# A change to a kernel

A Trainium2 kernel in raw Bass. Each change is traced through the code before it is run; then its result is given, and at the end why.

## The inputs

From the reference program:

~~~python
kernel_name = 'mk_flamingo_gated_d4_seqx_r4_7f114c'
~~~

The reference program's inputs, by name, type and shape:

~~~text
x: float32 [8, 512, 256]
ctx_1024: float32 [8, 512, 256]
itok_BxS2_0_2047: int32 [8, 512]
mask_BxS2_ik0: int32 [8, 512]
g_xattn: float32 [4]
g_ffn: float32 [4]
L0_xattn_Wq: float32 [256, 256]
L0_xattn_bq: float32 [256]
L0_xattn_Wk: float32 [256, 256]
L0_xattn_bk: float32 [256]
L0_xattn_Wv: float32 [256, 256]
L0_xattn_bv: float32 [256]
L0_xattn_Er: float32 [512, 16]
L0_ffn_w_gate: float32 [768, 256]
L0_ffn_w_up: float32 [768, 256]
L0_ffn_w_down: float32 [256, 768]
L1_xattn_Wq: float32 [256, 256]
L1_xattn_Wkv: float32 [256, 512]
L1_xattn_Wproj: float32 [256, 256]
L1_xattn_bproj: float32 [256]
L1_ffn_router_w: float32 [16, 256]
L1_ffn_correction_bias: float32 [16]
L1_ffn_gate_w: float32 [16, 256, 64]
L1_ffn_up_w: float32 [16, 256, 64]
L1_ffn_down_w: float32 [16, 64, 256]
L1_ffn_shared_gate_w: float32 [512, 256]
L1_ffn_shared_up_w: float32 [512, 256]
L1_ffn_shared_down_w: float32 [256, 512]
L2_xattn_igate_w: float32 [8, 768]
L2_xattn_igate_b: float32 [8]
L2_xattn_fgate_w: float32 [8, 768]
L2_xattn_fgate_b: float32 [8]
L2_xattn_ln_scale: float32 [256]
L2_ffn_wqkv: float32 [2, 256, 1536]
L2_ffn_q_scale: float32 [2, 64]
L2_ffn_k_scale: float32 [2, 64]
L2_ffn_wo: float32 [2, 512, 256]
L2_ffn_ln_g: float32 [2, 256]
L2_ffn_ln_b: float32 [2, 256]
L2_ffn_w1: float32 [2, 256, 1364]
L2_ffn_b1: float32 [2, 1364]
L2_ffn_w2: float32 [2, 682, 256]
L2_ffn_b2: float32 [2, 256]
L3_xattn_Wq: float32 [256, 256]
L3_xattn_bq: float32 [256]
L3_xattn_Wk: float32 [256, 256]
L3_xattn_bk: float32 [256]
L3_xattn_Wv: float32 [256, 256]
L3_xattn_bv: float32 [256]
L3_xattn_Wo: float32 [256, 256]
L3_xattn_bo: float32 [256]
L3_ffn_router_prob: float32 [4, 512, 4]
L3_ffn_norm_w: float32 [256]
L3_ffn_norm_b: float32 [256]
L3_ffn_q_w: float32 [256, 256]
L3_ffn_q_b: float32 [256]
L3_ffn_k_w: float32 [256, 256]
L3_ffn_k_b: float32 [256]
L3_ffn_v_w: float32 [256, 256]
L3_ffn_v_b: float32 [256]
L3_ffn_o_w: float32 [256, 256]
L3_ffn_o_b: float32 [256]
~~~

## The kernel

This version passes the check below. Parts that the changes do not touch are left out, as marked.

~~~python
from contextlib import ExitStack, contextmanager
import concourse.bass as bass
from concourse import mybir
STAGES = (0, 1, 2, 3, 4, 5, 6, 7)
F32 = mybir.dt.float32
BF16 = mybir.dt.bfloat16
F32R = mybir.dt.float32r
ALU = mybir.AluOpType
ACT = mybir.ActivationFunctionType
AX = mybir.AxisListType
P = 128
NB = 8
S = 512
D = 256
NT = S // P
TT = NB * NT
KT = D // P
TOK = NB * S
BIG = 1.0e30
LN_EPS = 1e-5
ds = bass.ds
TERMS = ((1, 1), (1, 2), (2, 1), (1, 3), (3, 1), (2, 2))
def alone(eng):
    eng.nop(nofuse=True)
class Chain:
    def __init__(self, eng, sem):
        self.eng, self.sem, self.base, self.n = eng, sem, 0, 0
    def at(self, base):
        self.base, self.n = base, 0
    def mark(self, ins):
        ins.then_inc(self.sem, 1)
        self.n += 1
        return self.n
    def wait(self, n=None):
        self.eng.wait_ge(self.sem, self.base + (self.n if n is None else n))
# ... lines 36 to 38 left out
    def done(self, k):
        assert self.n == k, (self.n, k)
@contextmanager
def phase(nc, name, sems):
    with ExitStack() as ctx:
        got = {s: nc.alloc_semaphore(f"{name}_{s}") for s in sems.split()}
        def sb(what, shape, dt=F32):
            return ctx.enter_context(nc.sbuf_tensor(f"{name}_{what}", shape, dt))
        def ps(what, shape, dt=F32):
            return ctx.enter_context(nc.psum_tensor(f"{name}_{what}", shape, dt))
        yield got, sb, ps
    nc.clear_and_free_semaphores(list(got.values()))
    nc.all_engine_barrier()
def w_view(w):
    return w.rearrange("(k p) n -> p k n", p=P)
def constants(nc, G, a):
    with phase(nc, "const", "loaded cast done") as (s, sb, ps):
        masks32 = sb("masks32", [P, 3, P])
        graw = sb("graw", [P, 8])
        with nc.Block() as block:
            @block.sync
            def _(sp):
                sp.dma_start(G.X[:, :, :], a["x"].rearrange("b (t p) d -> p (b t) d", p=P)).then_inc(s["loaded"], 16)
                sp.dma_start(G.ident[:, :], a["c_ident"]).then_inc(s["loaded"], 16)
                sp.dma_start(masks32[:, :, :], a["c_masks"].rearrange("m p c -> p m c")).then_inc(s["loaded"], 16)
                sp.dma_start(graw[:, 0:4], a["g_xattn"].unsqueeze(0).broadcast_to([P, 4])).then_inc(s["loaded"], 16)
                sp.dma_start(graw[:, 4:8], a["g_ffn"].unsqueeze(0).broadcast_to([P, 4])).then_inc(s["loaded"], 16)
            @block.scalar
            def _(act):
                act.wait_ge(s["loaded"], 80)
                nc.scalar.activation(G.gate[:, :], graw[:, :], ACT.Tanh).then_inc(s["done"], 1)
            @block.vector
# ... lines 71 to 76 stand in the diff
def store(nc, G, a):
    with phase(nc, "store", "stored") as (s, sb, ps):
        with nc.Block() as block:
            @block.sync
            def _(sp):
                sp.dma_start(a["out"].rearrange("b (t p) d -> p (b t) d", p=P), G.X[:, :, :]).then_inc(s["stored"], 16)
                sp.wait_ge(s["stored"], 16)
def qkv(nc, G, name, src, jobs, weights, vjob, ctx=None, affine=None, tile_k=None, nlog=0):
    nj = len(jobs)
    scaled = sorted({(j[3], j[4]) for j in jobs if j[3] and j[4] != 1.0})
    with phase(nc, name, "w c0 c1 c_free stats rstd xn xn_free xt_ps xt_ps_free xt xt_free "
               "job job_free q32 q32_free parts parts_st0 parts_st1 v v_free v_sb v_st0 v_st1 dvc poolc actc") as (s, sb, ps):
# ... lines 89 to 92 left out
        st = sb("st", [P, NT, 6])
# ... lines 94 to 98 left out
        parts = sb("parts", [P, 2, 3, S], BF16)
# ... lines 100 to 107 left out
        with nc.Block() as block:
            @block.sync
            def _(sp):
                for c in ("parts_st0", "parts_st1", "v_st0", "v_st1"):
                    sp.sem_inc(s[c], 16)
                for k, (view, shape) in weights.items():
                    sp.dma_start(W[k][tuple(slice(None) for _ in shape)], view).then_inc(s["w"], 16)
                def load(b, p):
                    if ctx is not None:
                        sp.wait_ge(s["c_free"], b + 1)
                        sp.dma_start(cT[:, p], ctx.rearrange("(k p) t -> p k t", p=P)[:, :, ds(b * S, S)]).then_inc(s[f"c{p}"], 16)
                def save(b, p):
                    for j, (wn, blk, sc, bias, scale, dst, row) in enumerate(jobs):
                        sp.wait_ge(s["parts"], b * nj + j + 1)
                        alone(sp)
                        sp.dma_start(dst.rearrange("r f t -> f r t")[row:row + P, :, ds(b * S, S)],
                                     parts[:, j % 2]).then_inc(s[f"parts_st{j % 2}"], 16)
# ... lines 125 to 152 left out
            def _(dve):
                ch = Chain(dve, s["dvc"])
                dve.sem_inc(s["q32_free"], 2)
                def rows(b, p, before):
                    ch.at(before)
                    for t in range(NT):
                        last = nc.vector.bn_stats(st[:, t, :], src[:, ds(b * NT + t, 1), :].rearrange("p o d -> p (o d)"))
                    ch.link(last)
                    alone(dve)
                    for t in range(NT):
                        last = nc.vector.bn_aggr(mv[:, p, t, :], st[:, t, :])
                    last.then_inc(s["stats"], 1)
                    dve.wait_ge(s["rstd"], b + 1)
                    dve.wait_ge(s["xn_free"], b + 1)
                    for t in range(NT):
                        last = nc.vector.tensor_scalar(xn[:, p, t, :], src[:, ds(b * NT + t, 1), :].rearrange("p o d -> p (o d)"),
                                                       mv[:, p, t, 0:1], rstd[:, p, t:t + 1], ALU.subtract, ALU.mult)
                    last.then_inc(s["xn"], 1)
                def split(b, before):
                    ch.at(before)
                    for j in range(nj):
                        dve.wait_ge(s["q32"], b * nj + j + 1)
                        q = q32[:, j % 2, :]
                        k = (nj + 1 - j % 2) // 2
                        dve.wait_ge(s[f"parts_st{j % 2}"], b * (16 * k) + 16 * (j // 2) + 16)
                        ch.link(nc.vector.tensor_copy(parts[:, j % 2, 0, :], q))
                        ch.link(nc.vector.tensor_tensor(r1[:, :], q, parts[:, j % 2, 0, :], ALU.subtract))
                        ch.link(nc.vector.tensor_copy(parts[:, j % 2, 1, :], r1[:, :]))
                        ch.link(nc.vector.tensor_tensor(r2[:, :], r1[:, :], parts[:, j % 2, 1, :], ALU.subtract))
                        ch.link(nc.vector.tensor_copy(parts[:, j % 2, 2, :], r2[:, :]))
                        dve.sem_inc(s["parts"], 1)
                        dve.sem_inc(s["q32_free"], 1)
# ... lines 185 to 234 left out
            def _(pe):
# ... lines 236 to 239 left out
                with pe.Fori(0, NB // 2) as it:
                    for p in range(2):
# ... lines 242 to 255 left out
                        order = list(enumerate(jobs))
                        for j, (wn, blk, sc, bias, scale, dst, row) in order:
# ... lines 258 to 262 left out
                            if tile_k:
                                for t in range(NT):
                                    ks = tile_k(t)
# ... lines 266 to 274 left out
                        for v in range(NVB):
                            pe.wait_ge(s["v_free"], b * NVB + v + 1)
                            for t in range(v * VT, (v + 1) * VT):
                                o = vps[:, v % 2, (t % VT) * VW:(t % VT + 1) * VW]
                                ks = tile_k(t) if tile_k else [(k, P) for k in range(KT)]
# ... lines 280 to 288 left out
def attention(nc, G, name, qs, ks, vs, H, DH, blocks, masks, odst, sums, rel=None):
    NC = max(1, 6 * DH // P + (6 * DH % P > 0)) if DH < 64 else 3
    TPC = 6 // NC
    KR = TPC * DH
    HD, VW = H * DH, DH + 1
    GH = 4
    NG = H // GH
# ... lines 296 to 301 left out
    UW = WMAX if windowed else S
    nload = 13
    with phase(nc, name, "in0 in1 loaded qk_free vh vones rel0 rel1 score least expo turned cp_dve cp_act pv "
               "o_free o_st0 o_st1") as (s, sb, ps):
        Q = sb("Q", [P, 2, NC, H, S], BF16)
        K = sb("K", [P, 2, NC, H, S], BF16)
        V = sb("V", [P, 2, NT, HD])
# ... lines 309 to 311 left out
        nmax = sb("nmax", [P, 2, NT])
# ... lines 313 to 354 left out
        def copied(u):
            lo, hi = blocks(u.t)
            src = tps[:, u.t % 2, 0:width[u.t]]
# ... lines 358 to 360 left out
            dst = expT[:, u.slot % 2, :].rearrange("p (k q) -> p k q", q=UW)[:, lo:hi, u.t * P:(u.t + 1) * P]
            return dst, src.rearrange("p (k q) -> p k q", q=P)
        with nc.Block() as block:
# ... lines 364 to 380 left out
            def _(sp):
                for i in range(2):
                    sp.sem_inc(s[f"o_st{i}"], 32)
                def load(n, slot):
                    if rel is None:
                        return
                    sp.wait_ge(s["least"], n * NT + NT)
                    alone(sp)
                    for t in range(NT):
                        w = width[t]
                        row = rel[t][ds(n, 1), P - 1:]
                        skewed = bass.AP(row.tensor, row.offset, [[w - 1, P], [1, w]])
                        sp.dma_start(relsb[:, slot % 2, OFF[t]:OFF[t] + w], skewed).then_inc(s[f"rel{slot % 2}"], 16)
# ... lines 394 to 423 left out
            def _(pe):
                pe.sem_inc(s["qk_free"], 2)
                def scores(u):
                    if u.first:
                        pe.wait_ge(s["loaded"], u.it * 2 + u.p + 1)
                    wait(pe, "expo", u.n * NT + u.t - 3)
                    lo, hi = blocks(u.t)
                    o = sps[:, u.t, 0:width[u.t]]
                    for i, (kb, m) in enumerate(masks(u.t)):
                        nc.tensor.matmul(o[:, (kb - lo) * P:(kb - lo + 1) * P], G.identb[:, :], G.masks[:, m, :],
                                         start=i == 0, stop=False, skip_group_check=True)
                    for c in range(NC):
                        last = nc.tensor.matmul(o, Q[0:KR, u.p, c, ds(u.h, 1), u.t * P:(u.t + 1) * P].rearrange("p o t -> p (o t)"),
                                                K[0:KR, u.p, c, ds(u.h, 1), lo * P:hi * P].rearrange("p o t -> p (o t)"),
                                                start=False, stop=c == NC - 1, skip_group_check=True)
                    last.then_inc(s["score"], 1)
# ... lines 440 to 466 left out
            def _(dve):
                dve.sem_inc(s["o_free"], 2)
# ... lines 469 to 471 left out
                def values(p, h, slot):
                    nc.vector.tensor_copy(Vh[:, slot, :, 0:DH], V[:, p, :, ds(h * DH, DH)]).then_inc(s["vh"], 1)
                def step(at):
# ... lines 475 to 479 left out
                    if rel is not None:
                        alone(dve)
                        nc.vector.tensor_tensor_reduce(out=summed[:, u.t, 0:w], in0=sps[:, u.t, 0:w],
                                                       in1=relsb[:, u.slot % 2, OFF[u.t]:OFF[u.t] + w], scale=1.0, scalar=3.0e38,
                                                       op0=ALU.add, op1=ALU.min, accum_out=nmax[:, u.slot % 2, u.t:u.t + 1]).then_inc(s["least"], 1)
                    else:
                        nc.vector.tensor_reduce(nmax[:, u.slot % 2, u.t:u.t + 1], sps[:, u.t, 0:w], AX.X, ALU.max, negate=True).then_inc(s["least"], 1)
                    u = at(TURN)
                    if u and u.t % 2 == 0:
                        dve.wait_ge(s["turned"], u.n * NT + u.t + 1)
                        nc.vector.tensor_copy(*copied(u)).then_inc(s["cp_dve"], 1)
                def head(at, t, g):
# ... lines 492 to 498 left out
                    if t == NT - 1:
                        if u.slot % 2 == 0:
                            dve.wait_ge(s[f"o_st{u.slot // 2}"], g * 32 + 32)
                        dve.wait_ge(s["pv"], u.n + 1)
                        alone(dve)
                        nc.vector.tensor_copy(osb[:, u.slot, :], ops[:, u.slot % 2, :]).then_inc(s["o_free"], 1)
# ... lines 505 to 508 left out
            def _(act):
                def step(at):
                    u = at(EXPO)
                    if u:
# ... lines 513 to 515 left out
                        nc.scalar.activation(prob[:, u.t, 0:w], source, ACT.Exp, scale=1.0 if rel is None else -1.0,
                                             bias=nmax[:, u.slot % 2, u.t:u.t + 1]).then_inc(s["expo"], 1)
                    u = at(TURN)
                    if u and u.t % 2:
                        act.wait_ge(s["turned"], u.n * NT + u.t + 1)
                        nc.scalar.copy(*copied(u)).then_inc(s["cp_act"], 1)
                walk(act, step, lambda at, t, g: None)
def split_qkv(nc, G, name, src, jobs, weights, vjob, ctx=None, affine=None, tile_k=None):
    nj = len(jobs)
    scaled = sorted({(j[0], j[4]) for j in jobs if j[4] != 1.0} | {(j[3], j[4]) for j in jobs if j[3] and j[4] != 1.0})
    vw, vsrc, vb, vdst, H, DH = vjob
    VT = NT // 2
    with phase(nc, name, "w ws c0 c1 c_free stats rstd xn xn_free xt_ps xt_ps_free xt xt_free "
               "job job_free hi lo v v_free v_sb ones st0 st1 st2 st3 v_st0 v_st1 dvc poolc") as (s, sb, ps):
# ... lines 530 to 533 left out
        st = sb("st", [P, NT, 6])
        mv = sb("mv", [P, 2, NT, 2])
        rstd = sb("rstd", [P, 2, NT])
        parts = sb("parts", [P, nj, 2, S])
        vsb = sb("vsb", [P, 2, NT, H, DH + 1])
        xps = ps("xps", [P, KT, S])
        jps = ps("jps", [P, nj, S])
        vps = ps("vps", [P, 2, S])
        with nc.Block() as block:
            @block.sync
            def _(sp):
# ... lines 545 to 551 stand in the diff
                    if ctx is not None:
                        sp.wait_ge(s["c_free"], b + 1)
                        sp.dma_start(cT[:, p], ctx.rearrange("(k p) t -> p k t", p=P)[:, :, ds(b * S, S)]).then_inc(s[f"c{p}"], 16)
                def save(b, p):
# ... lines 556 to 562 stand in the diff
                load(1, 1)
                with sp.Fori(0, NB // 2 - 1) as it:
                    for p in range(2):
                        b = it * 2 + p
                        load(b + 2, p)
                        save(b, p)
# ... lines 569 to 575 stand in the diff
            def _(pool):
                ch = Chain(pool, s["poolc"])
                for p in range(2):
                    nc.gpsimd.memset(vsb[:, p, :, :, DH:DH + 1], 1.0).then_inc(s["ones"], 1)
                with pool.Fori(0, NB // 2) as it:
                    for p in range(2):
                        b = it * 2 + p
# ... lines 583 to 587 left out
                        ch.done(1)
            @block.vector
            def _(dve):
# ... lines 591 to 593 left out
                dve.wait_ge(s["ones"], 2)
                def rows(b, p):
                    ch.at(b)
                    for t in range(NT):
                        last = nc.vector.bn_stats(st[:, t, :], src[:, ds(b * NT + t, 1), :].rearrange("p o d -> p (o d)"))
                    ch.link(last)
                    alone(dve)
                    for t in range(NT):
                        last = nc.vector.bn_aggr(mv[:, p, t, :], st[:, t, :])
                    last.then_inc(s["stats"], 1)
                    dve.wait_ge(s["rstd"], b + 1)
                    dve.wait_ge(s["xn_free"], b + 1)
                    for t in range(NT):
                        last = nc.vector.tensor_scalar(xn[:, p, t, :], src[:, ds(b * NT + t, 1), :].rearrange("p o d -> p (o d)"),
                                                       mv[:, p, t, 0:1], rstd[:, p, t:t + 1], ALU.subtract, ALU.mult)
                    last.then_inc(s["xn"], 1)
                def lower(b, p, it):
                    for j, (wn, blk, sc, bias, scale, dst, row) in enumerate(jobs):
                        dve.wait_ge(s["hi"], b * nj + j + 1)
                        lo, hi = parts[:, j, 1, :].bitcast(F32R), parts[:, j, 0, :]
# ... lines 614 to 617 left out
                        ins.then_inc(s["lo"], 1)
# ... lines 619 to 635 left out
            def _(act):
# ... lines 637 to 643 left out
                act.wait_ge(s["ones"], 2)
                with act.Fori(0, NB // 2) as it:
                    for p in range(2):
                        b = it * 2 + p
                        act.wait_ge(s["xt_ps"], b + 1)
                        act.wait_ge(s["xt_free"], b + 1)
                        for k in range(KT):
                            if affine:
                                last = nc.scalar.activation(xT[:, p, k, :], xps[:, k, :], ACT.Identity,
                                                            scale=W[affine[0]][:, k:k + 1], bias=W[affine[1]][:, k:k + 1])
                            else:
                                last = nc.scalar.copy(xT[:, p, k, :], xps[:, k, :])
                        last.then_inc(s["xt"], 1)
                        for j, (wn, blk, sc, bias, scale, dst, row) in enumerate(jobs):
                            act.wait_ge(s["job"], b * nj + j + 1)
                            act.wait_ge(s[f"st{j}"], b * 16 + 16)
                            hi = parts[:, j, 0, :].bitcast(F32R)
                            if bias:
                                ins = nc.scalar.activation(hi, jps[:, j, :], ACT.Identity, bias=W[bias][:, blk:blk + 1])
                            else:
                                ins = nc.scalar.copy(hi, jps[:, j, :])
                            ins.then_inc(s["hi"], 1)
                        if not vb:
                            act.wait_ge(s[f"v_st{p}"], it * 16 + 16)
                            for v in range(2):
                                act.wait_ge(s["v"], b * 2 + v + 1)
# ... lines 670 to 672 left out
            def _(pe):
# ... lines 674 to 689 left out
                def body(b, p, it, more, first=False):
# ... lines 691 to 693 left out
                    for j, (wn, blk, sc, bias, scale, dst, row) in enumerate(jobs):
# ... lines 695 to 697 left out
                        if not first:
                            pe.wait_ge(s["lo"], (b - 1) * nj + j + 1)
                        o, w, x = jps[:, j, :], W[wn], source(sc)
                        if tile_k:
                            for t in range(NT):
                                ks = tile_k(t)
# ... lines 704 to 712 left out
                    for v in range(2):
                        if not first:
                            pe.wait_ge(s["v_sb"], (b - 1) * 2 + v + 1)
                        for t in range(v * VT, (v + 1) * VT):
                            o = vps[:, v, (t % VT) * D:(t % VT + 1) * D]
                            ks = tile_k(t) if tile_k else [(k, P) for k in range(KT)]
# ... lines 719 to 734 left out
def grouped_attention(nc, G, name, qs, ks, vs, H, DH, odst, sums, maskrow=None):
    HPT = 2
    ROW = 64 if DH == 16 else 0
    HG = 4 if DH == 16 else 2
    PPG = HG // HPT
    NG = H // HG
    COL = P // HG
    KS = 3 * DH
    KA = KS + (1 if maskrow is not None else 0)
    KB = KA + 2
    VW = DH + 1
    NS = NG * NT
    RING = 4
    SHIFT_AT = 2 * HG
    RPG = -(-(HG * NT + 1) // 3) * 3
# ... lines 750 to 763 stand in the diff
        aps = ps("aps", [P, 2, HPT, S])
        bps = ps("bps", [P, 3, S])
        ops = ps("ops", [P, S])
        Qr, Kr = Q[:, :, :, :].bitcast(F32R), K[:, :, :, :].bitcast(F32R)
        def operand(x, rows, p, h, cols):
            if ROW:
                r = (h % 2) * ROW
                return x[r:r + rows, p, h // 2, cols]
            return x[0:rows, p, h, cols]
        def place(G1, kb, j):
            return G1 * RPG + kb * HG + j + (1 if kb >= 2 else 0)
        def slot_of(kb, j):
            return place(0, kb, j) % 3
        with nc.Block() as block:
            @block.sync
            def _(sp):
                one = G.ones[0:1, :].unsqueeze(1).broadcast_to([1, HF * S // P, P])
                for p in range(2):
                    for r in range(RP):
                        rows = [(K, KA), (K, KA + 1)] + ([(Q, KS)] if maskrow is not None else [])
                        for x, row in rows:
                            sp.dma_start(x[r * ROW + row:r * ROW + row + 1, p].rearrange("o h (a c) -> o (h a) c", c=P), one).then_inc(s["ones"], 16)
                    sp.sem_inc(s[f"o_st{p}"], 32 * HG)
                def save(b, p):
                    sp.wait_ge(s["o_free"], 1 + (b + 1) * NG)
                    alone(sp)
                    for j in range(HG):
                        sp.dma_start(odst.rearrange("(g j d) t -> j d g t", j=HG, d=DH)[j, :, :, ds(b * S, S)],
                                     osb[j * COL:j * COL + DH, p]).then_inc(s[f"o_st{p}"], 16)
                        sp.dma_start(sums.rearrange("(g j) t -> j g t", j=HG)[j:j + 1, :, ds(b * S, S)],
                                     osb[j * COL + DH:j * COL + VW, p]).then_inc(s[f"o_st{p}"], 16)
                def shift(p1, g1, G1):
                    sp.wait_ge(s["shift_cp"], G1 + 1)
                    alone(sp)
                    for j in range(HG):
                        h = g1 * HG + j
                        r = (h % 2) * ROW + KA
# ... lines 801 to 811 stand in the diff
                        windows(it * 2 + 2 - p, p)
                windows(NB - 1, 1)
                save(NB - 1, 1)
                for p in range(2):
                    sp.wait_ge(s[f"o_st{p}"], 32 * HG + 32 * HG * NB // 2)
            def steps(eng, step):
                with eng.Fori(0, NB // 2) as it:
                    for p in range(2):
                        for g in range(NG):
                            for kb in range(NT):
                                step(it, p, g, kb)
            def ahead(it, p, g, k):
                if g + k < NG:
                    return p, it, g + k
                return 1 - p, it + p, g + k - NG
            @block.tensor
            def _(pe):
                def scores(p, G0, g, t, i, free=True):
                    a = (G0 * NT + t) * PPG + i
                    if free:
                        pe.wait_ge(s["maxed"], a - 1)
                    for x in range(HPT):
                        h = g * HG + i * HPT + x
                        last = nc.tensor.matmul(aps[:, (t * PPG + i) % 2, x, :], operand(Qr, KA, p, h, slice(t * P, (t + 1) * P)),
                                                operand(Kr, KA, p, h, slice(0, S)), start=True, stop=True)
                    last.then_inc(s["score"], 1)
                def shift(G1, slot, bank, at=None):
# ... lines 839 to 853 stand in the diff
                                     operand(Qr, KB, p, h, slice(0, S)), start=True, stop=True).then_inc(s["tscore"], 1 + (PAD if end else 0))
                def step(it, p, g, kb):
                    b = it * 2 + p
# ... lines 857 to 917 stand in the diff
                steps(dve, step)
            @block.gpsimd
# ... lines 920 to 968 stand in the diff
                    alone(act)
                    nc.scalar.copy(ssb[:, slot, :].bitcast(F32R), bps[0:2 * HG, bank, :]).then_inc(s["shift_cp"], 1)
                    act.wait_ge(s["shift_cp"], G1 + 1)
# ... lines 972 to 978 stand in the diff
                    end = kb == NT - 1 and j == HG - 1
                    nc.scalar.activation(expT[:, kb % RING, j, :], bps[:, slot_of(kb, j), :], ACT.Exp).then_inc(s["expo"], 1 + (PAD if end else 0))
# ... lines 981 to 997 stand in the diff
def rel_scores(nc, G, name, qs, er, rel):
    H, DH = 16, 16
    KR = 6 * DH
    with phase(nc, name, "er cast erp q0 q1 q_free mm mm_free_a mm_free_v cp_a cp_v st0 st1 dvc") as (s, sb, ps):
        er32 = sb("er32", [KR, S])
        erk = sb("erk", [KR, S], BF16)
        r1 = sb("r1", [KR, S])
        pbf = sb("pbf", [DH, 3, S], BF16)
        Q = sb("Q", [KR, 2, H, S], BF16)
# ... lines 1007 to 1009 left out
        with nc.Block() as block:
            @block.gpsimd
            def _(pool):
# ... lines 1013 to 1016 left out
                with pool.Fori(0, NB // 2) as it:
                    for p in range(2):
                        b = it * 2 + p
                        pool.wait_ge(s["q_free"], b + 1)
                        for i, (qp, kp) in enumerate(TERMS):
                            pool.dma_start(Q[i * DH:(i + 1) * DH, p],
                                           qs[qp - 1].rearrange("(h d) t -> d h t", d=DH)[:, :, ds(b * S, S)]).then_inc(s[f"q{p}"], 16)
            @block.sync
            def _(sp):
                for hp in range(2):
                    sp.sem_inc(s[f"st{hp}"], 16 * NT)
                with sp.Fori(0, NB * H // 2) as i:
                    for hp in range(2):
# ... lines 1030 to 1033 left out
                        for t in range(NT):
                            w = (t + 1) * P
                            sp.dma_start(rel[t][ds(n, 1), :].rearrange("o (p c) -> (o p) c", c=w),
                                         out[:, hp, OFF[t]:OFF[t] + w]).then_inc(s[f"st{hp}"], 16)
                for hp in range(2):
                    sp.wait_ge(s[f"st{hp}"], 16 * NT + 16 * NT * NB * H // 2)
# ... lines 1040 to 1093 left out
def outproj(nc, G, name, src, w, shape, bias, gate, onto, also=None, tile_k=None, sums=None, H=16):
    KO = shape[1]
    DH = KO * P // H
    HK = P // DH
    DMAS = 1 + (1 if bias is not None else 0)
    with phase(nc, name, "sums rsums rsums_st rows w sel gb o0 o1 r r_free xn y y_free biased dvc") as (s, sb, ps):
        W = sb("W", shape)
        rs = sb("rs", [P, H * TOK // P])
        rows = sb("rows", [H, TOK])
# ... lines 1103 to 1111 left out
        with nc.Block() as block:
            @block.sync
            def _(sp):
# ... lines 1115 to 1118 left out
                def load(b, p):
                    sp.dma_start(xT[:, p], src.rearrange("(k p) t -> p k t", p=P)[:, :, ds(b * S, S)]).then_inc(s[f"o{p}"], 16)
# ... lines 1121 to 1133 left out
            def _(pe):
# ... lines 1135 to 1141 left out
                def project(b, p):
                    pe.wait_ge(s["xn"], (b + 1) * KO)
                    for v in range(2):
                        pe.wait_ge(s["y_free"], b * 2 + v + 1)
                        alone(pe)
                        for t in (2 * v, 2 * v + 1):
                            ks = tile_k(t) if tile_k else [(k, P) for k in range(KO)]
# ... lines 1149 to 1184 left out
            def _(dve):
                ch = Chain(dve, s["dvc"])
                K = 4 if also is not None else 2
# ... lines 1188 to 1227 left out
def normalise(nc, G, name, src, dst, absmax=None):
    with phase(nc, name, "stats rstd dvc poolc") as (s, sb, ps):
        st = sb("st", [P, TT, 6])
# ... lines 1231 to 1273 left out
def turn(nc, G, name, src, dst, quant=None):
    with phase(nc, name, "ready turned copied dvc") as (s, sb, ps):
        rows = sb("rows", [P, 2, NT, D])
# ... lines 1277 to 1296 left out
                pe.sem_inc(s["turned"], 2)
# ... lines 1298 to 1378 left out
                    nc.tensor.transpose(wps[:, n % 2, 0:P], src, G.ident[:, :]).then_inc(s["turned"], 1)
# ... lines 1380 to 1388 left out
        def sb(name, shape, dt=F32):
            return ctx.enter_context(nc.sbuf_tensor(name, shape, dt))
        G.quant = sb("quant", [P, 5, 2])
# ... lines 1392 to 1564 left out
def route(nc, G, name, xT, rw, bias, combT):
    E, GR, EPG, TOPG, TOPK = 16, 4, 4, 2, 4
    QT = TT // 4
    with phase(nc, name, "w lg lg_cp lt sc comb ct ct_cp dvc") as (s, sb, ps):
        RW = sb("RW", [P, KT, E])
        cb = sb("cb", [P, E])
        before = sb("before", [P, E, E])
        lg = sb("lg", [E, 2, S])
        score = sb("score", [P, TT, E])
        biased = sb("biased", [P, TT, E])
        comb = sb("comb", [P, TT, E])
        hi = sb("hi", [P, TT, GR, 2])
        lo = sb("lo", [P, TT, GR, 2])
        gs = sb("gs", [P, TT, GR])
        g2 = sb("g2", [P, TT, GR])
# ... lines 1580 to 1667 left out
def gated_mlp(nc, G, name, front, wg, wu, wd, NF, func, onto, gate, bg=None, bu=None, bd=None, combT=None, routed=0):
    shift = isinstance(front, tuple)
    nw = len(wg) + len(wu) + len(wd) + (4 if bg is not None else 0) + (1 if shift else 0) + (1 if combT is not None else 0)
    with phase(nc, name, "w in0 in1 in_free xn xn_free stats rstd xt_ps xt_ps_free xt xt_free g g_free u u_free c c_free gl gl_free "
# ... lines 1672 to 1683 left out
        if shift:
            rows = sb("rows", [P, 2, NT, D])
# ... lines 1686 to 1688 left out
            st = sb("st", [P, NT, 6])
# ... lines 1690 to 1892 left out
def rotary_qkv(nc, G, name, src, wqkv, q_scale, k_scale, qs, ks, vs):
    H, DH = 8, 64
# ... lines 1895 to 1899 left out
    with phase(nc, name, "w zero in0 in1 xt_ps xt qk v v_sb v_st0 v_st1 sq ss held rn qn crossed straight rot "
               "tp p1 r1 p2 pp p_st0 p_st1 tab") as (s, sb, ps):
        W = sb("W", [P, KT, 3 * HD])
        rows = sb("rows", [P, 2, NT, D])
# ... lines 1904 to 1913 left out
        parts = sb("parts", [P, 2, 2, 3, NT, S], BF16)
# ... lines 1915 to 2218 left out
def cell(nc, G, name, qs, ks, vs, Mrow, gT, eT, ln_scale, gate):
    H, DH = 8, 32
    NC, TPC, KR = 2, 3, 96
# ... lines 2222 to 2224 left out
    with phase(nc, name, "w qk0 qk1 qk_free v0 v1 ones m0 m1 m_free diag score d ct vh pv o_free turned out_free stats rstd tri dvc poolc") as (s, sb, ps):
        Q = sb("Q", [P, 2, NC, H, S], BF16)
        K = sb("K", [P, 2, NC, H, S], BF16)
        V = sb("V", [P, 2, NT, H, DA])
# ... lines 2229 to 2237 left out
        st = sb("st", [P, NT, 6])
# ... lines 2239 to 2245 left out
        with nc.Block() as block:
# ... lines 2247 to 2304 left out
            def _(pe):
                pe.sem_inc(s["qk_free"], 2)
                def scores(p, b, h, k):
                    w = (NT - k) * P
                    for c in range(NC):
                        last = nc.tensor.matmul(sps[:, k % 2, 0:w], K[0:KR, p, c, ds(h, 1), k * P:(k + 1) * P].rearrange("p o t -> p (o t)"),
                                                Q[0:KR, p, c, ds(h, 1), k * P:S].rearrange("p o t -> p (o t)"), start=c == 0, stop=c == NC - 1)
                    last.then_inc(s["score"], 1)
# ... lines 2313 to 2363 left out
            def _(dve):
# ... lines 2365 to 2369 left out
                dve.sem_inc(s["o_free"], 2)
# ... lines 2371 to 2373 left out
                    nc.vector.tensor_copy(osb[:, ds(h, 1), :].rearrange("d o t -> d (o t)"), hps[:, slot, :]).then_inc(s["o_free"], 1)
                def head(p, b, h, slot, first=False):
                    n = b * H + h
                    nc.vector.tensor_copy(Vh[:, slot, :, :], V[:, p, :, ds(h, 1), :].rearrange("p t o d -> p (t o) d")).then_inc(s["vh"], 1)
                    for k in range(NT):
# ... lines 2379 to 2381 left out
                        dve.wait_ge(s["score"], n * NT + k + 1)
                        dve.wait_ge(s["d"], n * NT + k + 1)
                        nc.vector.scalar_tensor_tensor(C[:, k, 0:w], sps[:, k % 2, 0:w], SC, decay[:, k, 0:w], ALU.mult, ALU.mult).then_inc(s["ct"], 1)
                def sequence(p, it):
# ... lines 2386 to 2395 left out
                    dve.wait_ge(s["turned"], b + 1)
# ... lines 2397 to 2419 left out
                    ch.link(nc.vector.tensor_tensor(hs[:, :, :], hs[:, :, :], lns[:, :].unsqueeze(1).broadcast_to([P, NT, D]), ALU.mult))
                    x = G.X[:, ds(b * NT, NT), :].rearrange("p t d -> p (t d)")
                    ch.link(nc.vector.scalar_tensor_tensor(x, hs[:, :, :].rearrange("p t d -> p (t d)"), G.gate[:, gate:gate + 1], x, ALU.mult, ALU.add))
                    ch.done(KCH)
# ... lines 2424 to 2428 left out
def program(nc, a):
    G = Globals()
    with ExitStack() as ctx:
        def sb(name, shape, dt=F32):
            return ctx.enter_context(nc.sbuf_tensor(name, shape, dt))
        def dram(name, shape, dt=F32):
            return nc.dram_tensor(name, shape, dt).ap()
# ... lines 2436 to 2441 stand in the diff
        G.mhalf = sb("mhalf", [P, 32])
        G.qs = dram("q_parts", [3, 512, TOK], BF16)
        G.ks = dram("k_parts", [3, 512, TOK], BF16)
# ... lines 2445 to 2452 stand in the diff
            rel = [dram(f"rel{t}", [NB * 16, P * (t + 1) * P]) for t in range(NT)]
            qkv(nc, G, "a0", G.X,
                [("wk", i, "c", "bk", 1.0, ks, i * P) for i in range(KT)] + [("wq", i, "x", "bq", -0.25, qs, i * P) for i in range(KT)],
                {"wq": (w_view(a["L0_xattn_Wq"]), [P, KT, D]), "wk": (w_view(a["L0_xattn_Wk"]), [P, KT, D]),
                 "wv": (w_view(a["L0_xattn_Wv"]), [P, KT, D]), "bq": (a["L0_xattn_bq"], [P, KT]),
                 "bk": (a["L0_xattn_bk"], [P, KT]), "bv": (a["L0_xattn_bv"].unsqueeze(0), [1, D])},
                ("wv", "c", "bv", G.vs, D), ctx=a["ctx_T"])
            rel_scores(nc, G, "r0", qs, a["L0_xattn_Er"], rel)
            attention(nc, G, "t0", qs, ks, G.vs, 16, 16, lambda t: (0, t + 1), lambda t: [(t, 2)], G.osT, G.sums, rel=rel)
            outproj(nc, G, "o0", G.osT, w_view(a["c_eye"]), [P, KT, D], None, 0, G.X, sums=G.sums)
# ... lines 2463 to 2466 left out
        if 2 in STAGES:
            maskrow = dram("mask_row", [NB, S])
# ... lines 2469 to 2553 left out
def rotary_tables(np):
    DH, WINDOW = 64, 128
# ... lines 2556 to 2563 left out
    turned = [np.concatenate(x, 1) for x in ((cos * scale, cos * scale), (-sin * scale, sin * scale), (cos / scale, cos / scale), (-sin / scale, sin / scale))]
# ... lines 2565 to 2606 left out
~~~

## The check

Each version is built for the chip and then run in the instruction-level simulator with its race detector on. The run must end, and the outputs must be finite and agree with the reference within bounds. A version can fail by a data race, a semaphore race, a deadlock, NaN or inf, wrong values, a read of memory that it has not written, or a refusal by the build. The simulator fills memory that was never written with NaN and refuses most reads of bytes that still belong to an earlier tile.

## Change 1, to the kernel above

~~~diff
--- before.py
+++ after.py
@@ -71,6 +71,7 @@
             def _(dve):
                 dve.wait_ge(s["loaded"], 80)
                 nc.vector.tensor_copy(G.identb[:, :], G.ident[:, :])
+                nc.vector.tensor_copy(G.identr[:, :].bitcast(F32R), G.ident[:, :])
                 nc.vector.tensor_copy(G.masks[:, :, :], masks32[:, :, :])
                 nc.vector.memset(G.ones[:, :], 1.0)
                 nc.vector.memset(G.mhalf[:, :], -0.5).then_inc(s["done"], 1)
@@ -545,7 +546,7 @@
                 for k, (view, shape) in weights.items():
                     sp.dma_start(W[k][tuple(slice(None) for _ in shape)], view).then_inc(s["w"], 16)
                 for j in range(nj):
-                    sp.sem_inc(s[f"st{j}"], 16)
+                    sp.sem_inc(s[f"st{j}"], 32)
                 for p in range(2):
                     sp.sem_inc(s[f"v_st{p}"], 16)
                 def load(b, p):
@@ -556,7 +557,9 @@
                     for j, (wn, blk, sc, bias, scale, dst, row) in enumerate(jobs):
                         sp.wait_ge(s["lo"], b * nj + j + 1)
                         alone(sp)
-                        sp.dma_start(dst.rearrange("r f t -> f r t")[row:row + P, :, ds(b * S, S)], parts[:, j]).then_inc(s[f"st{j}"], 16)
+                        for i in range(2):
+                            sp.dma_start(dst.rearrange("(h i d) t -> i h d t", i=2, d=DH)[i, row // DH:(row + P) // DH, :, ds(b * S, S)],
+                                         parts[:, j, i]).then_inc(s[f"st{j}"], 16)
                     sp.wait_ge(s["v_sb"], (b + 1) * 2)
                     sp.dma_start(vdst.rearrange("(t p) h d -> p t h d", p=P)[:, ds(b * NT, NT)], vsb[:, p]).then_inc(s[f"v_st{p}"], 16)
                 load(0, 0)
@@ -569,7 +572,7 @@
                 for p in range(2):
                     save(NB - 2 + p, p)
                 for j in range(nj):
-                    sp.wait_ge(s[f"st{j}"], 16 + 16 * NB)
+                    sp.wait_ge(s[f"st{j}"], 32 + 32 * NB)
                 for p in range(2):
                     sp.wait_ge(s[f"v_st{p}"], 16 + 16 * NB // 2)
             @block.gpsimd
@@ -750,14 +753,16 @@
     PAD = RPG - HG * NT - 1
     RP = 2 if ROW else 1
     HF = H // RP
-    nload = 6 * RP + (RP if maskrow is not None else 0)
-    PARTS = (0, 0, 1), (0, 1, 0)
-    with phase(nc, name, "qk0 qk1 v0 v1 ones score maxed split shift_cp shift_in0 shift_in1 tscore expo pv o_free o_st0 o_st1 poolc") as (s, sb, ps):
+    HL = HF // NG
+    nload = 4 * RP + (RP if maskrow is not None else 0)
+    DEPTH = 3
+    LEAD = DEPTH - 1
+    with phase(nc, name, "qk00 qk01 qk02 qk03 qk10 qk11 qk12 qk13 v0 v1 ones score maxed split shift_cp shift_in0 shift_in1 tscore expo pv o_free o_st0 o_st1 poolc") as (s, sb, ps):
         Q = sb("Q", [P, 2, HF, S])
         K = sb("K", [P, 2, HF, S])
         V = sb("V", [P, 2, NT, H, VW])
         expT = sb("expT", [P, RING, HG, S])
-        nmax = sb("nmax", [P, 2, NT, HG])
+        nmax = sb("nmax", [P, NG, NT, HG])
         mparts = sb("mparts", [P, 2, NT, 2, HG])
         ssb = sb("ssb", [2 * HG, 2, S])
         osb = sb("osb", [P, 2, NG, S])
@@ -801,11 +806,12 @@
                         sp.dma_start(Q[r:r + 2, p1, h // RP, :], ssb[j:j + HG + 1:HG, g1 % 2, :]).then_inc(s[f"shift_in{g1 % 2}"], 16)
                 def windows(b, p, first=False):
                     for g in range(NG):
-                        p1, g1 = (p, g + 1) if g + 1 < NG else (1 - p, 0)
-                        shift(p1, g1, b * NG + g + 1)
+                        p1, g1 = (p, g + LEAD) if g + LEAD < NG else (1 - p, g + LEAD - NG)
+                        shift(p1, g1, b * NG + g + LEAD)
                         if g == 0 and not first:
                             save(b - 1, 1 - p)
-                shift(0, 0, 0)
+                for g in range(LEAD):
+                    shift(0, g, g)
                 windows(0, 0, True)
                 with sp.Fori(0, NB // 2 - 1) as it:
                     for p in (1, 0):
@@ -839,15 +845,14 @@
                     pe.wait_ge(s["split"], G1 + 1)
                     if at is not None:
                         alone(pe)
-                        pe.wait_ge(s["expo"], at - 1)
+                        pe.wait_ge(s["expo"], at - 2 + LEAD)
                     for t in range(NT):
-                        last = nc.tensor.matmul(bps[0:2 * HG, bank, t * P:(t + 1) * P], mparts[:, slot, t, :, :].rearrange("p a b -> p (a b)"),
-                                                G.ident[:, :], start=True, stop=True)
+                        last = nc.tensor.matmul(bps[0:2 * HG, bank, t * P:(t + 1) * P], mparts[:, slot, t, :, :].rearrange("p a b -> p (a b)").bitcast(F32R),
+                                                G.identr[:, :].bitcast(F32R), start=True, stop=True)
                     last.then_inc(s["tscore"], 1)
-                def turned(p, G1, g, kb, j, free=True):
+                def turned(p, G1, g, kb, j, free=None):
                     q = place(G1, kb, j)
-                    if free:
-                        pe.wait_ge(s["expo"], q - 1)
+                    pe.wait_ge(s["expo"], q - 2 + LEAD if free is None else free)
                     h = g * HG + j
                     end = kb == NT - 1 and j == HG - 1
                     nc.tensor.matmul(bps[:, slot_of(kb, j), :], operand(Kr, KB, p, h, slice(kb * P, (kb + 1) * P)),
@@ -857,61 +862,62 @@
                     G0 = b * NG + g
                     if kb == 0 and g == 0:
                         pe.wait_ge(s[f"v{p}"], it * 16 + 16)
-                    if kb == 0 and g == NG - 2:
-                        pe.wait_ge(s[f"qk{1 - p}"], (it + p) * (16 * nload) + 16 * nload)
-                    p2, it2, g2 = ahead(it, p, g, 2)
+                    p2, it2, g2 = ahead(it, p, g, DEPTH)
+                    if kb == 0:
+                        pe.wait_ge(s[f"qk{p2}{g2}"], it2 * (16 * nload) + 16 * nload)
                     if kb == 1:
-                        shift(G0 + 1, (g + 1) % 2, SHIFT_AT % 3, G0 * RPG + SHIFT_AT)
+                        shift(G0 + LEAD, (g + LEAD) % 2, SHIFT_AT % 3, G0 * RPG + SHIFT_AT)
                     if kb == NT - 1:
                         p1, it1, g1 = ahead(it, p, g, 1)
                         G1, kb1 = G0 + 1, 0
-                        pe.wait_ge(s[f"shift_in{(g + 1) % 2}"], (it * NG + (p * NG + g + 1) // 2) * (16 * HG) + 16 * HG * (1 + (g + 1) % 2))
+                        pe.wait_ge(s[f"shift_in{(g + 1) % 2}"], (it * NG + (p * NG + g + 1) // 2) * (16 * HG) + 16 * HG)
                     else:
                         p1, g1, G1, kb1 = p, g, G0, kb + 1
                     for i in range(PPG):
                         for x in range(HPT):
                             turned(p1, G1, g1, kb1, i * HPT + x)
-                        scores(p2, G0 + 2, g2, kb, i)
+                        scores(p2, G0 + DEPTH, g2, kb, i)
                     if kb == 0:
                         pe.wait_ge(s["o_free"], G0 + 1)
                         alone(pe)
-                    pe.wait_ge(s["expo"], 2 + place(G0, kb, HG - 1))
+                    pe.wait_ge(s["expo"], 1 + LEAD + place(G0, kb, HG - 1))
                     for j in range(HG):
                         last = nc.tensor.matmul(ops[j * COL:j * COL + VW, :], V[:, p, kb, g * HG + j, :],
                                                 expT[:, kb % RING, j, :], start=kb == 0, stop=kb == NT - 1)
                     last.then_inc(s["pv"], 1)
                 pe.wait_ge(s["ones"], 16 * 2 * RP * (3 if maskrow is not None else 2))
-                pe.wait_ge(s["qk0"], 16 * nload)
-                for g in range(2):
+                for g in range(DEPTH):
+                    pe.wait_ge(s[f"qk0{g}"], 16 * nload)
                     for t in range(NT):
                         for i in range(PPG):
                             scores(0, g, g, t, i, free=(g * NT + t) * PPG + i >= 2)
-                shift(0, 0, 2)
+                for g in range(LEAD):
+                    shift(g, g, 2 - g)
                 pe.wait_ge(s["shift_in0"], 16 * HG)
                 for j in range(HG):
-                    turned(0, 0, 0, 0, j, free=j >= 2)
+                    turned(0, 0, 0, 0, j, max(LEAD, j - 2 + LEAD))
                 steps(pe, step)
             @block.vector
             def _(dve):
                 nc.vector.memset(ops[:, :], 0.0).then_inc(s["o_free"], 1)
                 def maxima(G0, g, t, i):
                     dve.wait_ge(s["score"], (G0 * NT + t) * PPG + i + 1)
-                    nc.vector.tensor_reduce(nmax[:, g % 2, t, i * HPT:(i + 1) * HPT], aps[:, (t * PPG + i) % 2], AX.X, ALU.max, negate=True).then_inc(s["maxed"], 1)
+                    nc.vector.tensor_reduce(nmax[:, g, t, i * HPT:(i + 1) * HPT], aps[:, (t * PPG + i) % 2], AX.X, ALU.max, negate=True).then_inc(s["maxed"], 1)
                 def step(it, p, g, kb):
                     b = it * 2 + p
                     G0 = b * NG + g
-                    p2, it2, g2 = ahead(it, p, g, 2)
+                    p2, it2, g2 = ahead(it, p, g, DEPTH)
                     if kb == 0:
                         dve.wait_ge(s["split"], G0 + 1)
                     for i in range(PPG):
-                        maxima(G0 + 2, g2, kb, i)
+                        maxima(G0 + DEPTH, g2, kb, i)
                     if kb == NT - 1:
                         if g == 0:
                             dve.wait_ge(s[f"o_st{p}"], it * (32 * HG) + 32 * HG)
                         dve.wait_ge(s["pv"], RING + G0 * NT + NT)
                         alone(dve)
                         nc.vector.tensor_copy(osb[:, p, g, :], ops[:, :]).then_inc(s["o_free"], 1)
-                for g in range(2):
+                for g in range(DEPTH):
                     for t in range(NT):
                         for i in range(PPG):
                             maxima(g, g, t, i)
@@ -920,49 +926,62 @@
             def _(pool):
                 ch = Chain(pool, s["poolc"])
                 pool.sem_inc(s["pv"], RING)
-                def load(p, b, values=True):
+                def rows(src, i, n, r, g, b):
+                    x = src.rearrange("(h i d) t -> h (i d) t", i=2, d=DH)[g * HG + r:g * HG + r + 1, i * DH:(i + n) * DH, ds(b * S, S)]
+                    return bass.AP(x.tensor, x.offset, [[TOK, n * DH], [RP * 2 * DH * TOK, HL], [1, S]])
+                def load(p, g, b):
+                    cols = slice(g * HL, (g + 1) * HL)
+                    sem = s[f"qk{p}{g}"]
                     for r in range(RP):
-                        for dst, order, src in ((Q, PARTS[0], qs), (K, PARTS[1], ks)):
-                            for i, part in enumerate(order):
-                                rows = slice(r * ROW + i * DH, r * ROW + (i + 1) * DH)
-                                pool.dma_start(dst[rows, p], src[part].rearrange("(g x d) t -> x d g t", x=RP, d=DH)[r, :, :, ds(b * S, S)]).then_inc(s[f"qk{p}"], 16)
+                        o = r * ROW
+                        pool.dma_start(Q[o + DH:o + KS, p, cols], rows(qs, 0, 2, r, g, b)).then_inc(sem, 16)
+                        pool.dma_start(K[o:o + 2 * DH, p, cols], rows(ks, 0, 2, r, g, b)).then_inc(sem, 16)
+                        pool.dma_start(Q[o:o + DH, p, cols], rows(qs, 0, 1, r, g, b)).then_inc(sem, 16)
+                        pool.dma_start(K[o + 2 * DH:o + KS, p, cols], rows(ks, 0, 1, r, g, b)).then_inc(sem, 16)
                         if maskrow is not None:
-                            pool.dma_start(K[r * ROW + KS:r * ROW + KS + 1, p], maskrow[ds(b, 1), :].unsqueeze(1).broadcast_to([1, HF, S])).then_inc(s[f"qk{p}"], 16)
-                    if values:
-                        pool.dma_start(V[:, p], vs.rearrange("(t p) h d -> p t h d", p=P)[:, ds(b * NT, NT)]).then_inc(s[f"v{p}"], 16)
-                def split(G1, slot):
+                            pool.dma_start(K[o + KS:o + KS + 1, p, cols], maskrow[ds(b, 1), :].unsqueeze(1).broadcast_to([1, HL, S])).then_inc(sem, 16)
+                def values(p, b):
+                    pool.dma_start(V[:, p], vs.rearrange("(t p) h d -> p t h d", p=P)[:, ds(b * NT, NT)]).then_inc(s[f"v{p}"], 16)
+                def split(G1, slot, part):
                     pool.wait_ge(s["maxed"], (G1 + 1) * NT * PPG)
                     alone(pool)
                     ch.at(G1)
-                    hi, lo = mparts[:, slot, :, 0, :], mparts[:, slot, :, 1, :]
+                    hi, lo = mparts[:, part, :, 0, :], mparts[:, part, :, 1, :]
                     ch.link(nc.gpsimd.tensor_copy(hi.bitcast(F32R), nmax[:, slot, :, :]))
                     nc.gpsimd.tensor_tensor(lo.bitcast(F32R), nmax[:, slot, :, :], hi, ALU.subtract).then_inc(s["split"], 1)
-                def windows(b, p):
+                def windows(b, p, then=False, last=False):
                     for g in range(NG):
                         G0 = b * NG + g
-                        pool.wait_ge(s["shift_cp"], G0 + 1)
-                        split(G0 + 2, g % 2)
-                load(0, 0)
-                load(1, 1)
-                split(0, 0)
-                split(1, 1)
+                        pool.wait_ge(s["shift_cp"], G0 + LEAD)
+                        split(G0 + DEPTH, (g + DEPTH) % NG, (g + DEPTH) % 2)
+                        if then or last and g < DEPTH:
+                            pool.wait_ge(s["tscore"], LEAD + (G0 + 1) * RPG)
+                            alone(pool)
+                            load(p, g, b + 2 if then else b)
+                for g in range(NG):
+                    load(0, g, 0)
+                    if g == 0:
+                        values(0, 0)
+                for g in range(NG):
+                    load(1, g, 1)
+                values(1, 1)
+                for g in range(DEPTH):
+                    if g > 1:
+                        pool.wait_ge(s["shift_cp"], g - 1)
+                    split(g, g, g % 2)
                 with pool.Fori(0, NB // 2 - 1) as it:
                     for p in range(2):
                         b = it * 2 + p
-                        windows(b, p)
-                        pool.wait_ge(s["tscore"], 1 + (b + 1) * NG * RPG)
-                        alone(pool)
+                        windows(b, p, then=True)
                         pool.wait_ge(s["pv"], RING + (b + 1) * NS)
                         alone(pool)
-                        load(p, b + 2)
-                windows(NB - 2, 0)
-                pool.wait_ge(s["tscore"], 1 + (NB - 1) * NG * RPG)
-                load(0, NB - 2, values=False)
+                        values(p, b + 2)
+                windows(NB - 2, 0, last=True)
                 windows(NB - 1, 1)
             @block.scalar
             def _(act):
                 def shift(G1, slot, bank, at=None, free=None):
-                    act.wait_ge(s["tscore"], 1 if at is None else at + 2)
+                    act.wait_ge(s["tscore"], G1 + 1 if at is None else at + 1 + LEAD)
                     if free is not None:
                         alone(act)
                         act.wait_ge(s[f"shift_in{slot}"], free)
@@ -972,7 +991,7 @@
                     act.sem_inc(s["expo"], 1)
                 def exponentials(G1, kb, j):
                     q = place(G1, kb, j)
-                    act.wait_ge(s["tscore"], q + 2)
+                    act.wait_ge(s["tscore"], q + 1 + LEAD)
                     if j == 0:
                         alone(act)
                         act.wait_ge(s["pv"], G1 * NT + kb + 1)
@@ -981,17 +1000,16 @@
                 def step(it, p, g, kb):
                     G0 = (it * 2 + p) * NG + g
                     if kb == 1:
-                        slot = (g + 1) % 2
-                        done = (it * NG + (p * NG + g + 1) // 2) * (16 * HG)
-                        shift(G0 + 1, slot, SHIFT_AT % 3, G0 * RPG + SHIFT_AT, done + slot * (16 * HG))
+                        done = (it * NG + (p * NG + g + LEAD) // 2) * (16 * HG)
+                        shift(G0 + LEAD, (g + LEAD) % 2, SHIFT_AT % 3, G0 * RPG + SHIFT_AT, done)
                     if kb == NT - 1:
                         G1, kb1 = G0 + 1, 0
                     else:
                         G1, kb1 = G0, kb + 1
                     for j in range(HG):
                         exponentials(G1, kb1, j)
-                act.sem_inc(s["shift_in1"], 16 * HG)
-                shift(0, 0, 2)
+                for g in range(LEAD):
+                    shift(g, g, 2 - g)
                 for j in range(HG):
                     exponentials(0, 0, j)
                 steps(act, step)
@@ -2436,6 +2454,7 @@
         G.X = sb("stream", [P, TT, D])
         G.ident = sb("ident", [P, P])
         G.identb = sb("identb", [P, P], BF16)
+        G.identr = sb("identr", [P, P])
         G.masks = sb("masks", [P, 3, P], BF16)
         G.gate = sb("gate", [P, 8])
         G.ones = sb("ones", [1, P])
@@ -2445,8 +2464,8 @@
         G.vs = dram("values", [TOK, D])
         G.osT = dram("attended", [D, TOK])
         G.sums = dram("sums", [16, TOK])
-        G.qh = dram("q_halves", [2, D, TOK])
-        G.kh = dram("k_halves", [2, D, TOK])
+        G.qh = dram("q_halves", [2 * D, TOK])
+        G.kh = dram("k_halves", [2 * D, TOK])
         constants(nc, G, a)
         qs, ks = G.qs[:, 0:D, :], G.ks[:, 0:D, :]
         if 0 in STAGES:
~~~

### Trace

1. The hunks, in order.
- `constants`: a new F32R copy into `G.identr`, on the vector engine.
- `split_qkv`, `sp`: initial increment of `st{j}` goes from 16 to 32.
- `save`: one DMA of `parts[:, j]` becomes two, each +16 on `st{j}`, with destination layout `(h i d) t`.
- Tail wait on `st{j}`: `32 + 32 * NB`.
- `grouped_attention` header: `DEPTH` 3, `LEAD` 2, eight `qk{p}{g}` semaphores, `nmax` with NG slots.
- `sp` windows, then PE `shift`/`turned`/`step`, DVE `maxima`, Pool loads and splits, ACT `shift`/`exponentials`: counts moved to the new lead.
- `program`: allocates `identr`; `qh` and `kh` become `[2 * D, TOK]`.

2. `identr`. The tile is allocated in `program`, and `constants` writes it after `dve.wait_ge(s["loaded"], 80)`. Its neighbours on the vector engine touch other bytes. The PE reads it in a later phase under the F32R bitcast with which it was written. `mparts` is likewise written through `bitcast(F32R)` on both halves. This closes: writer and reader agree. `identr` adds 512 bytes per partition and `nmax` doubles from a small size, so no space sum is warranted.

3. `save` addressing. With DH = 16 and row = 128, the slice takes heads 8 to 16, 16 rows each: 8*16*512 elements, equal to `parts[:, j, i]` at 128*512. Head h, half i, row d lands at h*32 + i*16 + d, within 512 rows. The destination slice has three dims against two at the source. Whether the builder accepts equal counts under unequal shapes is not shown, so the step stays open without a verdict on it.

4. `st{j}` accounting. Every party that raises it or waits for it:
- `sp.sem_inc(s[f"st{j}"], 32)` starts it at 32.
- Each `save` adds 2*16 = 32, so after the saves of batches 0..m the value is 32 + 32(m+1).
- The tail waits for 32 + 32*8 = 288, the right total.
- ACT, in unchanged lines: `act.wait_ge(s[f"st{j}"], b * 16 + 16)`, before `hi = parts[:, j, 0, :].bitcast(F32R)` is written.

Does the ACT wait still mean that the previous save has landed? In the old version b = 1 waited for 32, which was 16 initial plus one save. Now:
- b = 0: threshold 16, value 32, passes. Nothing has been stored, so this is harmless.
- b = 1: threshold 32, value 32 from the initial increment alone. It passes before any DMA of `save(0, 0)` completes.
- b = 2: threshold 48. Either of the two DMAs of batch 0, or a mix of their partial increments, can supply the 16, and batch 1 need not have been stored.
- b = 7: threshold 128. Three saves (32 + 96) suffice where seven are needed.

5. Does another chain order ACT's b = 1 write after the DMA read? `parts` is `[P, nj, 2, S]`: one slot per job, with no double buffer over batches, so b = 1 rewrites exactly the bytes of b = 0. ACT's other printed waits are `xt_ps`, `xt_free` and `job >= nj + j + 1`. The job matmul on PE waits for `s["lo"], (b - 1) * nj + j + 1`, which is DVE's completion of the low part. `save(0, 0)` waits for the same `lo` count before it issues. Thus `lo` for batch 0 releases both `sp`, which starts reading `parts[:, j, 0]`, and PE, which leads to ACT overwriting it. Neither waits for the other. The Trainium skill's DMA page says only the full completion increment shows that a DMA has finished; here ACT needs none of it.

6. Could the queue on `sp` help? `sp.dma_start` returns to the queue after issue, and ACT observes nothing from `sp` except `st`, already satisfied. In `save`, later jobs of batch 0 also wait behind earlier ones, which can only delay the reads. The DVE low-part write at b = 1 waits printed `hi >= nj + j + 1`, downstream of the same weak ACT wait. Lines 614 to 617 and the left-out PE lines are not visible, but the printed PE `lo` wait and the ACT sequence contain no store completion. The suspicion stands: a write-after-read conflict on SBUF `parts[:, j, 0, :]`, from batch 1 onward.

7. `rows` and loads in attention. For DH 16: HG = 4, NG = 4, RP = 2, HF = 8, HL = 2. The base head is g*4 + r with step 2 heads, and `operand` reads slot h // 2, which for group g is 2g and 2g+1. These match `cols`. Q receives halves (0, 0, 1) in rows 0..48 and K receives (0, 1, 0), the former `PARTS`. Four DMAs per r give `nload = 4 * RP`, plus RP for a mask. Closed.

8. Bank ring. Two prologue shifts use banks 2 and 1 and put 2 on `expo`. `turned` j = 0 and 1 wait for 2, j = 2 waits for 2, j = 3 for 3. Bank 1 is read by the second shift copy, which is the second `expo`, so j = 1 is covered. In the loop, `q - 2 + LEAD` = q against a baseline of 2 keeps the distance of three. Closed.

9. Shift slots. For G = 2, ACT's `done` is 1*16*HG, the landing of G = 0 in slot 0. PE for G1 = 1 waits 16*HG on slot 1 and for G1 = 2 waits 32*HG on slot 0, the second fill. For `mparts`, the Pool's third split waits for `shift_cp >= 1`, freeing part 0. In the loop, `split(G0 + 3)` waits for `shift_cp >= G0 + 2`, the reader of the same part. Closed.

10. Reloads and the tail. Pool reloads group g after `tscore >= 2 + (G0 + 1) * RPG`, past every `turned` of that group, which follows its scores. PE in the last batch asks at g = 1, 2, 3 for `qk0` groups 0, 1, 2 at it2 = 4, five loads. They come from one initial, three in the loop and one from `last and g < DEPTH`. No starvation.

11. Weighing. The attention rewrite holds where it could be followed. The fault met first lies in `split_qkv`: the ACT threshold kept its step of 16 while the semaphore now starts at 32 and moves by 32. At b = 1 nothing orders the ACT write of `parts` after the store's read, on any schedule. The ambiguous wait at b = 2 comes later, and wrong stored values are a possible consequence. A build refusal over the store's shape is the remaining alternative. The forecast is a data race on `parts` between the ACT write and the output DMA.

Verdict before the run: it fails with a data race (chance of passing: 3 in 100).

### Result

The version failed with a data race.

~~~text
RaceCondition: Single-core race (core 0)
WRITE(a1_parts) without proper synchronization with prior op READ(a1_parts) that updates a1_st0 to 48, but this WRITE only waited on a1_st0 >= 32 since its last clear or decrement (16 increments before that are not counted). The prior op is SDMA packets on HWDGE queue of SP (qSPDynamicHW) engines 0,1,2,3,4,5,6,7 (#1234 on engine 0).
Prior Instruction I-6998 :  SP DMACopy out=[dt.float32@k_halves_set:R[SP_tmp_6996][[131072, 8], [4096, 16], [1, 512]], R64[SP_bcreg1_lo:SP_bcreg1_hi]] in=[dt.float32@a1_parts_set:[[4096, 128], [1, 1], [1, 512]], R64[SP_bcreg1_lo:SP_bcreg1_hi]] queue=qSPDynamicHW mode=Copy oob_is_err=True cce_op=AluOpType.bypass single_packet=False ant_dge_precooked=False  update:S[a1_st0]+=16
Current Instruction I-7437 : ACT TensorCopy wait:S[a1_st0]>=R[Activation_tmp_7434] out=[dt.float32r@a1_parts_set:[[4096, 128], [1, 512]]] in=[dt.float32@a1_jps_set:[[2048, 128], [1, 512]]]  update:S[a1_hi]++1
~~~

## Trying a fix

Steps 4 and 5 found it: `b * 16 + 16` in the ACT wait on `st{j}`. The message shows `a1_st0 >= 32`, met by the initial 32, while the batch-0 store of `parts` (I-6998) raises `a1_st0` to 48 only later. The threshold must become `b * 32 + 32`.

~~~diff
--- before.py
+++ after.py
@@ -660,5 +660,5 @@
                         for j, (wn, blk, sc, bias, scale, dst, row) in enumerate(jobs):
                             act.wait_ge(s["job"], b * nj + j + 1)
-                            act.wait_ge(s[f"st{j}"], b * 16 + 16)
+                            act.wait_ge(s[f"st{j}"], b * 32 + 32)
                             hi = parts[:, j, 0, :].bitcast(F32R)
                             if bias:
~~~

At batch b the wait now needs the initial 32 and both stores of all b earlier batches, so ACT's write follows their reads. DVE's low part waits for `hi` and is ordered by the same wait. Batch 0 starts on the initial count, and each later batch needs only earlier saves, so no deadlock is visible. The remaining risk is a second fault in the attention rewrite or its left-out lines; the printed counts agree, so a pass is likely. Chance of passing: 84 in 100.

The patched version failed with a semaphore race.

~~~text
SemaphoreRace: Pool (I-11318) clears semaphore 116:t1_shift_in1 from 1088 to 0 but is not ordered after these increments of it, which may then land after it:
  SP (I-8024) (incremented it to 1040)
  SP (I-8025) (incremented it to 1056)
  SP (I-8026) (incremented it to 1072)
  SP (I-8027) (incremented it to 1088)
~~~

### A second try, on top of the first

The first fault is gone; another that it hid now shows, in attention phase `t1`. With `LEAD` 2, `windows` issues shifts up to G = 33 for 32 groups (`NB` 8, `NG` 4): 34 shifts, 17 per slot. At `16 * HG` = 64 each, slot 1 ends at 1088, so the four increments from 1040 to 1088 are the DMAs of G = 33. At G0 = 31 PE waits for G1 = 32, slot 0; ACT's last slot-1 wait is 1024. `sp` itself waits only for `o_st`, so Pool's clear can precede those landings. The line `shift(p1, g1, b * NG + g + LEAD)` set it off: formerly the last shift was G = 32, which PE awaited. A wait for slot 1's full count must precede the phase end; the `sp` tail already collects stores.

~~~diff
--- before.py
+++ after.py
@@ -821,4 +821,5 @@
                 for p in range(2):
                     sp.wait_ge(s[f"o_st{p}"], 32 * HG + 32 * HG * NB // 2)
+                sp.wait_ge(s["shift_in1"], 16 * HG * (NB * NG + LEAD) // 2)
             def steps(eng, step):
                 with eng.Fori(0, NB // 2) as it:
~~~

The new wait asks for 64 * 34 / 2 = 1088, exactly the final value in the message, so the clear follows all four landings. The wait stands after the issue of every shift and cannot block one, and ACT needs nothing later from `sp`. The last `qk` loads are awaited by PE at it2 = 4 and the `v` loads by their own count. What remains is a further fault in later stages or a wrong value, which the printed counts do not suggest. Chance of passing: 85 in 100.

The patched version passed the check.

The run confirms the full patch: both races are gone (not run on a chip). Both lines cure; the tail wait adds only the missing order, and no part of the change is given up. The first line alone got past the first race but never passed by itself, and the tail wait was not run without it. In the second try, "`sp` itself waits only for `o_st`" is false: it also waits for `shift_cp` and, in `save`, `o_free`; its tail alone asks only for `o_st`. The first try's "the printed counts agree" does not hold for `shift_in1`: no printed wait asked for its final 1088.

## Why change 1 failed

The deciding rule for the first fault is the Trainium skill's DMA page: only the full completion increment shows that a DMA has finished. Before the change the start value and the step of `st{j}` were both 16, so the unchanged ACT line demanded the previous save. A chip is exposed as well: ACT can overwrite high parts that the store is still reading, so wrong keys or queries reach `k_halves` or `q_halves` (not run).

The second fault has its own rule: a semaphore may be cleared only after every earlier increment of it is ordered before the clear. A DMA's full increment is reached only when its data has landed, so the issue of the DMA by `sp` gives no such order; a wait for the full count does. Before the change the last fill of each slot was awaited by PE for its own use.

The trace in hindsight. Steps 4 and 5 decided the first fault, and their values 32, 48 and 128 recount correctly. Step 3's doubt is settled: the message shows the store built and issued with three dims on each side.

Step 11's "The attention rewrite holds where it could be followed" is false, as the first try's run showed. Step 9 says "Closed" after checking early fills and the order inside the loop, but not whether the last fill of slot 1 is awaited before the phase ends; the patched version adds that wait. Step 5's list of ACT's other printed waits leaves out `ones` and, where `vb` is not set, `v` and `v_st{p}`, and so step 6's "ACT observes nothing from `sp` except `st`" is false: `sp`'s value stores raise `v_st{p}`. The conclusion stands, because before the write at b = 1 the only such wait asks for 16 on `v_st0`, which is its initial value.

To carry over. When a change splits one store into several DMAs on a semaphore, recompute every threshold on it, including those of engines the diff leaves alone. When a prefetch lead grows, also check that the last extra fills are awaited before the phase clears its semaphores.
